# A change to a kernel

A Trainium2 kernel in raw Bass. Each change is traced through the code before it is run; then its result is given, and at the end why.

## The inputs

The reference program's inputs, by name, type and shape:

~~~text
L0_attn_x: float32 [2, 1024, 128]
L0_attn_W_attn: float32 [128, 384]
L0_attn_b_attn: float32 [384]
L0_attn_W_proj: float32 [128, 128]
L0_attn_b_proj: float32 [128]
L0_ffn_weight: float32 [128, 128]
L0_ffn_ln_gamma: float32 [128]
L0_ffn_ln_beta: float32 [128]
L1_attn_Wq: float32 [1024, 128]
L1_attn_Wk: float32 [256, 128]
L1_attn_Wv: float32 [256, 128]
L1_attn_Wo: float32 [128, 1024]
L1_ffn_W_lin: float32 [128, 128]
L1_ffn_b_lin: float32 [128]
L1_ffn_gate_w: float32 [8, 128]
L1_ffn_left: float32 [8, 128, 4]
L1_ffn_right: float32 [8, 4, 128]
~~~

## The kernel

This version passes the check below. Parts that the changes do not touch are left out, as marked.

~~~python
from contextlib import ExitStack
import concourse.bass as bass
from concourse import mybir
F32 = mybir.dt.float32
BF16 = mybir.dt.bfloat16
F32R = mybir.dt.float32r
ALU = mybir.AluOpType
ACT = mybir.ActivationFunctionType
AX = mybir.AxisListType
RED = bass.bass_isa.ReduceOp
P = 128
B, T, C = 2, 1024, 128
NT = B * T // P
TPB = T // P
SPAN = 512
NSPAN = B * T // SPAN
TPS = SPAN // P
H0, D0 = 16, 8
GH = 4
NG = H0 // GH
GROUPS = [(b, g) for b in range(B) for g in range(NG)]
VW = 16
ALIBI_ROWS = 4
PRODUCTS = [(0, 0), (0, 1), (0, 2), (1, 0), (1, 1), (2, 0)]
MAX_K = ALIBI_ROWS + len(PRODUCTS) * D0
EXP_K = MAX_K + 3
HALF = P // 2
PAIRS = GH // 2
STRIP = 32
H1, KV1, D1 = 16, 4, 64
HPG = H1 // KV1
# ... lines 32 to 34 left out
PROJ_OF = [range(0, 4), range(4, 8), range(8, PROJ), range(0)]
V_BY_ACT = 0
SIN_SLOTS, TURN_SLOTS = 3, 4
E1, R1, TOPK = 8, 4, 2
# ... lines 39 to 45 stand in the diff
    WCOLS[_name] = (_at, _at + _n)
    _at += _n
NW = _at
FRONT, MID = WCOLS["bv"][0], WCOLS["q1"][0]
CCOLS = {}
_at = 0
for _name, _n in [("cos", T), ("sin", T), ("decay", H1 * P), ("qdec", QT * P), ("kdec", H1),
                  ("blkdec", 2 * QT)]:
    CCOLS[_name] = (_at, _at + _n)
    _at += _n
NC_ = _at
UNITS = [(0, [(0, 0, 512)]), (0, [(1, 1, 384), (3, 3, 128)]), (0, [(2, 2, 256)]),
         (1, [(0, 4, 512)]), (1, [(1, 4, 512)]), (1, [(2, 4, 512)]), (1, [(3, 4, 512)]),
         (1, [(4, 4, 512)]), (1, [(5, 5, 384), (7, 7, 128)]), (1, [(6, 6, 256)])]
# ... lines 60 to 110 stand in the diff
        def sb(name, shape, dt=F32, c=ctx):
            return c.enter_context(nc.sbuf_tensor(name, shape, dt))
        def sem(name):
            return ctx.enter_context(nc.semaphore(name))
        PS = ctx.enter_context(nc.psum_tensor("PS", [P, 8, 512], F32))
        x_sb = sb("x_sb", [P, NT, C])
        w_sb = sb("w_sb", [P, NW])
        c_sb = sb("c_sb", [P, NC_])
        right_sb = sb("right_sb", [E1 * R1, C])
        W = {n: w_sb[:, a:b] for n, (a, b) in WCOLS.items()}
        K = {n: c_sb[:, a:b] for n, (a, b) in CCOLS.items()}
        xn = sb("xn", [P, NT, C])
        xnT = sb("xnT", [P, B * T])
# ... lines 124 to 127 left out
        rstd2 = sb("rstd2", [P, NT])
        l0 = ExitStack()
        xn2T = sb("xn2T", [P, B * T], c=l0)
        split = ExitStack()
        part_a = sb("part_a", [P, 2, 3, T], BF16, split)
# ... lines 133 to 137 left out
        mrow = sb("mrow", [3 * GH, 2, T], BF16, l0)
        y = xnT[:, T:2 * T].rearrange("p (a n c) -> p a n c", n=TPS, c=C)
        yT = xn[:, TPB:NT, :].rearrange("p (a n) c -> p a (n c)", a=2)
        wq_a, wq_b, wq_c = xn[:, 0, :], xn[:, 1, :], W["ffn0"]
        vaug = sb("vaug", [P, NT, H0, VW], F32, l0)
        q_op = sb("q_op", [P, OP_SLOTS, PAIRS, T], BF16, l0)
        k_op = sb("k_op", [P, OP_SLOTS, PAIRS, T], BF16, l0)
        ops = (q_op, k_op)
        prob = sb("prob", [P, P_SLOTS, GH, SPAN], F32, l0)
# ... lines 147 to 160 stand in the diff
        twT = xn[0:E1 * R1, TPB:NT, :].rearrange("p (s n) c -> p s (n c)", s=2)
        oT = sb("oT", [P, 2, QT, SPAN], F32, l1)
        fT = sb("fT", [P, SPAN], F32, l1)
        vdec = sb("vdec", [P, 2, KV1, HPG, D1], F32, l1)
# ... lines 165 to 184 left out
        kept, top, col = of_spare(NT, 2 * E1), of_spare(NT, 8), of_spare(3, NT)
# ... lines 186 to 188 left out
        s_front, s_mid = sem("s_front"), sem("s_mid")
        s_pick = sem("s_pick")
        s_masks = sem("s_masks")
        s_big = sem("s_big")
# ... lines 193 to 195 left out
        s_std = sem("s_std")
        s_xn = sem("s_xn")
        fillA, freeA = sem("fillA"), sem("freeA")
# ... lines 199 to 202 left out
        s_left = sem("s_left")
        s_unit, s_unit_used = sem("s_unit"), sem("s_unit_used")
        s_scr = [sem(f"s_scr{i}") for i in range(B)]
        s_scr_fixed = sem("s_scr_fixed")
        s_rstd2 = sem("s_rstd2")
# ... lines 208 to 210 left out
        s_gmax = sem("s_gmax")
        s_gall = sem("s_gall")
        s_ffn = sem("s_ffn")
        s_clip = sem("s_clip")
        s_item = sem("s_item")
        s_used = [sem(f"s_used{i}") for i in range(2)]
        s_rmax, s_split, s_mpart = sem("s_rmax"), sem("s_split"), sem("s_mpart")
        s_mop = [sem(f"s_mop{i}") for i in range(2)]
        s_st = sem("s_st")
        s_exp = sem("s_exp")
        s_tri = sem("s_tri")
        s_pv = sem("s_pv")
        s_acc = sem("s_acc")
        s_out = sem("s_out")
        s_glx = sem("s_glx"); s_ex = sem("s_ex"); s_tw = sem("s_tw")
# ... lines 226 to 232 left out
        s_sc, s_sm = sem("s_sc"), sem("s_sm")
        s_kv = sem("s_kv")
        s_state, s_faded = sem("s_state"), sem("s_faded")
        s_o, s_oT = sem("s_o"), sem("s_oT")
# ... lines 237 to 243 stand in the diff
        def all_used(engine, n):
            for parity in range(2):
                engine.wait_ge(s_used[parity], (n - parity + 1) // 2)
        def part_of(m, a):
            i, n = divmod(m, 2)
            b, half = divmod(i, 2)
# ... lines 250 to 300 left out
        OP_EACH = 16 * 4
        SCR_EACH = 16 * 2 * len(PRODUCTS)
        @block.sync
        def _(sp):
# ... lines 305 to 312 stand in the diff
            sp.dma_start(w_sb[:, FRONT:MID], w[:, FRONT:MID]).then_inc(s_mid, 16)
            for b in range(B):
                sp.dma_start(q_scr[b, :, 0:ALIBI_ROWS, :], alibi_q).then_inc(s_scr_fixed, 16)
                for r0, r1, k0 in ((0, ALIBI_ROWS, 0), (MAX_K, EXP_K, ALIBI_ROWS)):
                    rows = alibi_k[k0:k0 + r1 - r0].rearrange("(o r) t -> o r t", o=1)
                    sp.dma_start(k_scr[b, :, r0:r1, :], rows.broadcast_to([H0, r1 - r0, T])).then_inc(s_scr_fixed, 16)
            def store_parts(b):
                for a in range(3):
                    for n in range(2):
                        sp.wait_ge(s_part[a], NSPAN * b + n + 3)
                        for j, product in enumerate(PRODUCTS):
                            if product[n] == a:
                                at = ALIBI_ROWS + D0 * j
                                sp.dma_start((q_scr, k_scr)[n][b, :, at:at + D0, :], parts[b][:, n, a, :]).then_inc(s_scr[b], 16)
            def load_ops(n):
                b, g = GROUPS[n]
                slot = n % OP_SLOTS
                if n >= OP_SLOTS:
                    sp.wait_ge(s_st, GH * NU * (n - OP_SLOTS + 1))
                if n == 1:
                    sp.wait_ge(s_scr_fixed, 16 * 3 * B)
                if n == 1 or n == NG:
                    sp.wait_ge(s_scr[b], SCR_EACH)
                for odd in range(2):
# ... lines 337 to 362 stand in the diff
                    return
                for m in ms:
                    n = PROJ * i + m
                    sp.wait_ge(s_pj_free, PJ_at[("p", i, m)] + 1)
                    if n >= TURN_SLOTS:
                        wait_rotated(sp, n - TURN_SLOTS + 1)
                    for odd in range(2):
                        sp.dma_start(turned[odd:P:2, n % TURN_SLOTS, :], by_sin[1 - odd:P:2, n % SIN_SLOTS, :]).then_inc(s_turned[n % TURN_SLOTS], 16)
            def store_out(i):
                sp.wait_ge(s_pj_free, PJ_at[("back", i)] + 1)
                sp.dma_start(ot[:, TPS * i:TPS * i + TPS, :], x_sb[:, TPS * i:TPS * i + TPS, :]).then_inc(s_out, 16)
# ... lines 374 to 382 left out
        def _(pe):
            mm, tr = nc.tensor.matmul, nc.tensor.transpose
# ... lines 385 to 399 left out
            for i in FIRST:
                pe.wait_ge(s_xn, TPS * (i + 1))
# ... lines 402 to 412 left out
            def item(k):
                kind, n, u = ITEMS[k]
                if k >= 2:
                    used(pe, k - 2)
# ... lines 417 to 450 stand in the diff
                    o = PS[:, ring:ring + 2, :]
                    if kind == "yt":
                        pe.wait_ge(s_acc, 1 + 2 * NG)
                        for m in range(2):
# ... lines 455 to 472 left out
                    else:
                        if kind == "xn2T":
                            pe.wait_ge(s_xn2, TPB * (n + 1))
                        else:
                            pe.wait_ge(s_xn, NT + TPB * (n + 1))
                        for j in range(TPB):
# ... lines 479 to 494 stand in the diff
                        pe.wait_ge(s_exp, k - ST_BANKS + 1)
                at = 0
                for j, i0, nn in UNITS[u][1]:
                    for h in heads:
                        rows = rows_of(h, EXP_K)
# ... lines 500 to 504 left out
            def pv(s):
                n, u = divmod(s, NU)
                b, g = GROUPS[n]
                half, segs = UNITS[u]
                pe.wait_ge(s_exp, GH * (s + 1))
# ... lines 510 to 512 left out
                at = 0
                for j, i0, nn in segs:
                    c0 = P * i0 - SPAN * half
                    for h in range(GH):
                        last = mm(PS[STRIP * h:STRIP * h + VW, 7, c0:c0 + nn], vaug[:, TPB * b + j, g * GH + h, :],
                                  prob[:, s % P_SLOTS, h, at:at + nn], start=(j == 0),
# ... lines 519 to 555 stand in the diff
                for half in range(2):
                    if s < NSTEP:
                        scores(s, range(GH // 2 * half, GH // 2 * (half + 1)))
                    for k in (beside[:len(beside) // 2], beside[len(beside) // 2:])[half]:
# ... lines 560 to 562 left out
            pe.wait_ge(s_exp, GH * NSTEP)
            all_used(pe, len(ITEMS))
            pe.wait_ge(s_acc, 1 + 2 * len(GROUPS))
            pe.wait_ge(s_ffn, 1)
            pe.wait_ge(s_clip, B)
            def turn_heads(i, g):
                b, half = divmod(i, 2)
                ps = unit_d(("yt", i, g))
# ... lines 571 to 574 left out
            def outputs_turned(i):
                ps = unit_a(("yT", i))
# ... lines 577 to 580 left out
            def project(i):
                ps = unit_a(("proj", i))
# ... lines 583 to 585 left out
            def back(i):
                pe.wait_ge(freeA, A_at[("proj", i)] + 1)
                ps = unit_d(("back", i))
# ... lines 589 to 607 left out
            def chunk_vk(c):
# ... lines 609 to 611 left out
                ps = bank7(("vk", c))
# ... lines 613 to 617 left out
            def score_pair(c, pr):
# ... lines 619 to 623 left out
                tiles = slice(HPG * pr, HPG * pr + HPG)
                for n, (k_part, q_part) in enumerate(((k_hi, q_hi), (k_hi, q_lo), (k_lo, q_hi))):
                    for q in range(2):
                        rows = slice(D1 * q, D1 * q + D1)
# ... lines 628 to 631 left out
            def mix(c, pr):
                first = c % TPB == 0
# ... lines 634 to 649 left out
            def kv_sums(c):
# ... lines 651 to 656 left out
                for g in range(KV1):
                    pr, q = divmod(g, 2)
                    last = mm(PS[D1 * q:D1 * q + D1, 6, 256 * pr:256 * pr + 256],
                              vk[:, c % 2, KV1 * D1 + D1 * g:KV1 * D1 + D1 * g + D1],
                              vdec[:, c % 2, g, :, :].rearrange("p h e -> p (h e)"), start=True, stop=True,
                              skip_group_check=True)
# ... lines 663 to 693 left out
            def turn_weighted(i):
                ps = bank7(("twT", i))
# ... lines 696 to 740 left out
        def _(v):
            n_dve = [0]
            vec = nc.vector
            def link(ins):
                n_dve[0] += 1
                ins.then_inc(dve, 1)
                v.wait_ge(dve, n_dve[0])
            def note(ins):
                n_dve[0] += 1
                return ins.then_inc(dve, 1)
            def settle():
                v.wait_ge(dve, n_dve[0])
            def moments(b, eps, load=False):
                tiles = range(TPB * b, TPB * b + TPB)
# ... lines 755 to 775 left out
            def left(m):
                v.wait_ge(s_part[0], m + 1)
                vec.scalar_tensor_tensor(out=rest[:, m, :], in0=PS[:, FRONT_BANK[m], :], scalar=W["bk"] if m % 2 else small[:, 7:8],
                                         in1=part_of(m, 0), op0=ALU.add, op1=ALU.subtract).then_inc(s_left, 1)
            def third(m):
                v.wait_ge(s_part[1], m + 1)
                vec.tensor_tensor(part_of(m, 2), rest[:, m, :], part_of(m, 1), ALU.subtract).then_inc(s_part[2], 1)
            moments(0, 1e-5, load=True)
            v.wait_ge(s_front, 16)
            vec.tensor_scalar(W["attn"][:, 0:C], W["attn"][:, 0:C], float(D0) ** -0.5, None, ALU.mult).then_inc(s_wq, 1)
            vec.tensor_scalar(small[:, 7:8], W["bq"], float(D0) ** -0.5, None, ALU.mult).then_inc(s_wq, 1)
# ... lines 787 to 791 left out
                left(m)
                third(m - 1)
            third(NSPAN - 1)
            normalise(1, 1)
# ... lines 796 to 803 stand in the diff
                link(vec.tensor_reduce(small[:, 0:1], W["ffn0"], AX.X, ALU.add, apply_absolute_value=True))
                vec.tensor_reduce(small[:, 1:2], xn2T[:, :], AX.X, ALU.max, apply_absolute_value=True).then_inc(s_gmax, 1)
            def ternary():
                v.wait_ge(s_gall, 2)
# ... lines 808 to 817 left out
                vec.tensor_scalar(wq_c[:, :], wq_b[:, :], small[:, 6:7], None, ALU.mult).then_inc(s_ffn, 1)
            def quantise():
                top_q = 128.0 - 1e-5
                for h in range(B):
                    cs = slice(T * h, T * h + T)
                    link(vec.tensor_scalar(xn2T[:, cs], xn2T[:, cs], small[:, 5:6], top_q, ALU.mult, ALU.min))
                    vec.tensor_scalar(xn2T[:, cs], xn2T[:, cs], -top_q, None, ALU.max).then_inc(s_clip, 1)
            vec.memset(PS[:, 7, :], 0.0).then_inc(s_acc, 1)
            def item(k):
                kind, n, u = ITEMS[k]
                if kind in BY_ACT:
                    return
                v.wait_ge(s_item, k + 1)
# ... lines 831 to 850 stand in the diff
                        if m == 0:
                            note(ins)
                    ins.then_inc(done, 1)
# ... lines 854 to 860 stand in the diff
                    vec.tensor_copy(xnT[:, T * n:T * n + T], both.rearrange("p a c -> p (a c)")).then_inc(done, 1)
# ... lines 862 to 867 stand in the diff
                return vec.tensor_tensor(y[:, i % 2, :, GH * D0 * g:GH * D0 * (g + 1)].rearrange("p n (h d) -> p n h d", d=D0),
                                         ps[:, :, 0:D0].rearrange("p (n h) d -> p n h d", h=GH),
                                         rden[:, g % 2, :].rearrange("p (n h a) -> p n h a", h=GH, a=1)
                                         .broadcast_to([P, TPS, GH, D0]), ALU.mult)
            def add_to_x(i, ps):
                xs = x_sb[:, TPS * i:TPS * i + TPS, :]
# ... lines 874 to 885 stand in the diff
                if s == FFN_STEP:
                    largest()
                if s == FFN_STEP + 2:
                    ternary()
                    quantise()
            def after_attention():
                v.wait_ge(s_big, 48)
# ... lines 893 to 930 left out
            def rope(i, ms):
                if i == NSPAN:
                    return
                for m in ms:
# ... lines 935 to 943 left out
                    dst = kr[:, i % 2, m, :] if m < 2 else qr[:, i % 2, m - 2, :]
                    note(vec.tensor_tensor(dst, PS[:, k % 2, :], K["cos"][:, t], ALU.mult))
                    if n >= SIN_SLOTS:
                        q, slot = divmod(n - SIN_SLOTS, TURN_SLOTS)
# ... lines 948 to 956 left out
            def low_parts(c, pairs):
# ... lines 958 to 961 left out
                for pr in pairs:
# ... lines 963 to 965 left out
                    tiles = slice(HPG * pr, HPG * pr + HPG)
# ... lines 967 to 971 left out
            def advance(c):
# ... lines 973 to 978 left out
                for q in range(2):
                    rows = slice(D1 * q, D1 * q + D1)
                    new = PS[rows, 6, :].rearrange("p (k e) -> p k e", e=D1)
                    dst = state[rows, (c + 1) % 2, :, rows]
# ... lines 983 to 1024 left out
        def _(a):
            sca = nc.scalar
            def wait_a(name):
                k = A_at[name]
                a.wait_ge(fillA, k + 1)
                return PS[:, bank_a(k)[0], :]
# ... lines 1031 to 1034 left out
            bias = (small[:, 7:8], W["bk"])
# ... lines 1036 to 1044 left out
            for m in range(NSPAN):
                a.wait_ge(s_qk, m + 1)
                sca.activation(part_of(m, 0), PS[:, FRONT_BANK[m], :], ACT.Identity, bias=bias[m % 2]).then_inc(s_part[0], 1)
# ... lines 1048 to 1051 left out
            def item(k):
                kind, n, u = ITEMS[k]
                if kind not in BY_ACT:
                    return
                ring = 3 + 2 * (k % 2)
                a.wait_ge(s_item, k + 1)
                if kind == "prep":
                    pair, o = divmod(u, 2)
# ... lines 1060 to 1067 stand in the diff
            for k, (name, i) in enumerate(UB):
                a.wait_ge(s_unit, k + 1)
# ... lines 1070 to 1075 stand in the diff
                             ps.rearrange("p (n h d) -> p n h d", n=TPS, d=D0)).then_inc(s_unit_used, 1)
                else:
                    m = 2 * i + "qk".index(name)
                    a.wait_ge(s_part[2], NSPAN)
                    sca.activation(rest[:, m - NSPAN, :], ps, ACT.Identity, bias=bias[m % 2]).then_inc(s_unit_used, 1)
                    a.wait_ge(s_unit_used, k + 1)
                    sca.copy(part_of(m, 0), rest[:, m - NSPAN, :]).then_inc(s_part[0], 1)
# ... lines 1083 to 1088 left out
            def acc(s):
                n, u = divmod(s, NU)
                if u in (2, 9):
                    a.wait_ge(s_pv, s + 1)
                    half = UNITS[u][0]
# ... lines 1094 to 1096 left out
            for s in range(NSTEP + 1):
# ... lines 1098 to 1108 left out
                        item(k)
                if s:
                    acc(s - 1)
                if s == LN1_STEP:
# ... lines 1113 to 1119 stand in the diff
                    return
                i, ch = divmod(c, TPS)
                t = slice(P * ch, P * ch + P)
                for pr in pairs:
# ... lines 1124 to 1129 left out
                    tiles = slice(HPG * pr, HPG * pr + HPG)
                    sca.copy(q_hi[:, c % 2, tiles, :], qr[:, i % 2, tiles, t]).then_inc(s_hi, 1)
                    if pr == 0:
                        sca.copy(k_hi[:, c % 2, :, :], kr[:, i % 2, :, t]).then_inc(s_hi, 1)
# ... lines 1134 to 1168 left out
            for c in range(NCH):
# ... lines 1170 to 1190 left out
                if c == GATE_CHUNK:
                    a.wait_ge(s_glx, 1)
                    sca.activation(ex[:, :, :], ex[:, :, :], ACT.Exp).then_inc(s_ex, 1)
# ... lines 1194 to 1198 left out
        def _(g_):
            po = nc.gpsimd
            po.memset(vaug[:, :, :, :], 0.0).then_inc(s_vaug, 1)
            g_.wait_ge(s_vaug, 1)
            po.memset(vaug[:, :, :, D0:D0 + 1], 1.0).then_inc(s_vaug, 1)
            for m in range(NSPAN, 2 * NSPAN):
                left = rest[:, m - NSPAN, :]
                g_.wait_ge(s_part[0], m + 1)
                po.tensor_tensor(left, left, part_of(m, 0), ALU.subtract).then_inc(s_left, 1)
                g_.wait_ge(s_part[1], m + 1)
# ... lines 1209 to 1228 stand in the diff
                    g_.wait_ge(s_unit, UB_AT["xnT", SECOND[-1]] + 1)
                po.tensor_scalar(xn[:, j, :], xn[:, j, :], rstd2[:, j:j + 1], None, ALU.mult).then_inc(s_xn2, 1)
            def whole_sums():
                g_.wait_ge(s_gmax, 1)
# ... lines 1233 to 1240 stand in the diff
                        if at == 0:
                            g_.wait_ge(s_exp, GH * (s + 1))
                        blk = prob[:, s % P_SLOTS, :, at:at + P]
# ... lines 1244 to 1251 stand in the diff
                    whole_sums()
            g_.wait_ge(s_acc, 1 + 2 * len(GROUPS))
            g_.wait_ge(s_big, 48)
            po.memset(state[:, :, :, :], 0.0).then_inc(s_zero, 1)
            def rotate(i, ms):
                if i == NSPAN:
                    return
                for m in ms:
                    n = PROJ * i + m
                    g_.wait_ge(s_turned[n % TURN_SLOTS], 32 * (n // TURN_SLOTS + 1))
                    dst, done = (kr[:, i % 2, m, :], s_kr) if m < 2 else (qr[:, i % 2, m - 2, :], s_qr)
                    po.tensor_tensor(dst, dst, turned[:, n % TURN_SLOTS, :], ALU.add).then_inc(done, 1)
# ... lines 1264 to 1306 left out
def _layer_1_constants():
# ... lines 1308 to 1317 left out
    tiles = _tile_heads()
# ... lines 1319 to 1322 left out
    return np.concatenate([parts[n].astype(np.float32) for n in CCOLS], axis=1)
def _layer_0_constants():
    import numpy as np
    bf = lambda v: (v.astype(np.float32).view(np.uint32) >> 16).astype(np.uint16)
    t = np.arange(T)
    coarse, fine = t // 4 * 4, t % 4
    one = np.ones(T)
    k_rows = np.stack([coarse, fine, one, one, one, one, one])
# ... lines 1331 to 1337 stand in the diff
            for j, product in enumerate(PRODUCTS):
                for o in range(2):
                    chosen[D0 * h + d, o, pair, product[o], at + ALIBI_ROWS + D0 * j + d] = 1.0
        for r in range(ALIBI_ROWS):
            chosen[ALIBI_ROWS * h + r, 0, pair, 3, at + r] = 1.0
# ... lines 1343 to 1352 stand in the diff
    from concourse.bass_utils import run_bass_kernel_spmd
    a = {k: np.asarray(v) for k, v in inputs.items()}
    wq, wk, wv, wo = (a["L1_attn_" + n] for n in ("Wq", "Wk", "Wv", "Wo"))
    def paired(wt, heads):
        return wt.reshape(heads, 2, D1 // 2, C).transpose(0, 2, 1, 3).reshape(heads * D1, C)
    heads = _tile_heads().reshape(-1)
    by_tile = lambda wt: wt.reshape(H1, D1, -1)[heads].reshape(H1 * D1, -1)
    col = lambda v: v.reshape(C, 1)
    parts = {
        "ident": np.eye(P, dtype=np.float32), "attn": a["L0_attn_W_attn"], "proj": a["L0_attn_W_proj"], "ffn0": a["L0_ffn_weight"],
        "q1": by_tile(paired(wq, H1)).T, "k1": paired(wk, KV1).T, "v1": wv.T,
        "wo1": by_tile(wo.T).reshape(QT, P, C).transpose(1, 0, 2).reshape(P, QT * C),
        "lin1": a["L1_ffn_W_lin"].T,
# ... lines 1366 to 1372 stand in the diff
        "x_dram": np.ascontiguousarray(a["L0_attn_x"].reshape(B * T, C)),
        "w_dram": np.ascontiguousarray(np.concatenate([parts[n] for n in WCOLS], axis=1)),
        "right_dram": np.ascontiguousarray(a["L1_ffn_right"].reshape(E1 * R1, C)),
        "const_dram": _layer_1_constants(), "alibi_q_dram": q_rows, "alibi_k_dram": k_rows, "masks_dram": masks, "chosen_dram": chosen,
    }
    nc = bacc.Bacc("TRN2", target_bir_lowering=False, num_devices=1)
    args = [nc.dram_tensor(n, v.shape, mybir.dt.from_np(v.dtype), kind="ExternalInput").ap() for n, v in arrays.items()]
    args.append(nc.dram_tensor("out_dram", (B * T, C), F32, kind="ExternalOutput").ap())
# ... lines 1381 to 1383 left out
~~~

## The check

Each version is built for the chip and then run in the instruction-level simulator with its race detector on. The run must end, and the outputs must be finite and agree with the reference within bounds. A version can fail by a data race, a semaphore race, a deadlock, NaN or inf, wrong values, a read of memory that it has not written, or a refusal by the build. The simulator fills memory that was never written with NaN and refuses most reads of bytes that still belong to an earlier tile.

## Change 1, to the kernel above

~~~diff
--- before.py
+++ after.py
@@ -39,7 +39,7 @@
 GL = E1 + E1 * R1
 WCOLS = {}
 _at = 0
-for _name, _n in [("ident", P), ("attn", 3 * C), ("bq", 1), ("bk", 1), ("bv", C), ("lng", 1), ("lnb", 1),
+for _name, _n in [("ident", P), ("attn", 3 * C), ("bq", 1), ("bk", 1), ("bv", 1), ("lng", 1), ("lnb", 1),
                   ("bproj", 1), ("ffn0", C), ("proj", C), ("q1", H1 * D1),
                   ("k1", KV1 * D1), ("v1", KV1 * D1), ("wo1", QT * C), ("lin1", C),
                   ("gl1", GL), ("blin", 1)]:
@@ -60,51 +60,66 @@
 NU = len(UNITS)
 NSTEP = NU * len(GROUPS)
 UNIT_W = [sum(n for _, _, n in segs) for _, segs in UNITS]
-ROUNDS = [[(7, 0, 4, 0)], [(7, 4, 4, 0)], [(6, 0, 4, 0)], [(6, 4, 3, 0), (0, 0, 1, 3)], [(5, 0, 4, 0)],
-          [(5, 4, 2, 0), (1, 0, 2, 2)], [(4, 0, 4, 0)], [(4, 4, 1, 0), (2, 0, 3, 1)], [(3, 0, 4, 0)]]
-MAXIMA = {7: (0, 8), 6: (8, 15), 0: (15, 16), 5: (16, 22), 1: (22, 24), 4: (24, 29), 2: (29, 32), 3: (32, 36)}
-NR = len(ROUNDS)
+DIAGONALS = {0: (3, 1, 0, 2), 3: (4, 5, 6, 7)}
+ROUNDS = [[(i, i, 1, at) for at, i in enumerate(DIAGONALS[0])],
+          [(1, 0, 1, 0), (3, 0, 3, 1)], [(2, 0, 2, 0), (6, 4, 2, 2)],
+          [(i, i, 1, at) for at, i in enumerate(DIAGONALS[3])],
+          [(7, 0, 4, 0)], [(7, 4, 3, 0), (5, 0, 1, 3)], [(5, 1, 4, 0)], [(4, 0, 4, 0)], [(6, 0, 4, 0)]]
+PLACE = {0: 4, 1: 0, 2: 8, 4: 12, 5: 16, 6: 20, 7: 24, 8: 28}
+MAXIMA = [{0: (6, 7, 1), 1: (0, 6, 5), 2: (7, 10, 1), 3: (1, 5, 1)},
+          {4: (24, 28, 1), 5: (19, 24, 1), 6: (28, 33, 1), 7: (12, 19, 1)}]
+NR, NR0 = len(ROUNDS), 3
 NMAX = NR * PAIRS
-NPART = 4 * NR
+MAX_OF = [(p, r) for rs in (range(NR0), range(NR0, NR)) for p in range(PAIRS) for r in rs]
+NPART = 33
 P_SLOTS = 3
 ST_BANKS = 3
 OP_SLOTS = 3
-FIRST_ITEMS = 28
-ITEM_RATE = 2.5
-LEAD = 14
-TAIL_STEP = NSTEP - LEAD - 1
+FIRST_ITEMS = 18
+ITEM_RATE = 5
+SOON, FULL_STEP = 32, 69
 WARM = 6
 def item_stream():
+    finish = [("yt", 0, 0), ("yt", 0, 1), ("yt", 1, 0), ("yT", 0, 0), ("yt", 1, 1), ("proj", 0, 0),
+              ("yT", 1, 0), ("back", 0, 0), ("proj", 1, 0), ("back", 1, 0)]
     out = [("prep", 0, w) for w in range(2 * PAIRS)]
     for n in range(len(GROUPS)):
         for u in range(NMAX):
             out.append(("max", n, u))
             if u == 2 and n:
-                out.append(("turn", n - 1, 0))
-    out += [("xn2T", b, 0) for b in range(B)] + [("turn", len(GROUPS) - 1, 0)]
-    return out, out + [("yt", 0, 0), ("yt", 0, 1), ("yt", 1, 0), ("yT", 0, 0), ("yt", 1, 1), ("proj", 0, 0),
-                       ("yT", 1, 0), ("back", 0, 0), ("proj", 1, 0), ("back", 1, 0), ("xn1T", 0, 0)]
-MAIN_ITEMS, ITEMS = item_stream()
+                out.append(("turn", n - 1, 1))
+            if u == NR0 * PAIRS + 2:
+                out.append(("turn", n, 0))
+            if u == 5 and n in (NG - 1, NG):
+                out.append(("xn2T", n - NG + 1, 0))
+            if n > NG and u % 2 and (n, u) >= (NG + 1, 3) and finish:
+                out.append(finish.pop(0))
+            if (n, u) == (NG + 2, 15):
+                out.append(("xn1T", 0, 0))
+    return out + [("turn", len(GROUPS) - 1, 1)]
+ITEMS = item_stream()
 PREP = 2 * PAIRS
-TURN_AT = {n: k for k, (kind, n, _) in enumerate(ITEMS) if kind == "turn"}
+TURN_AT = {(n, u): k for k, (kind, n, u) in enumerate(ITEMS) if kind == "turn"}
 ITEM_AT = {(kind, n): k for k, (kind, n, u) in enumerate(ITEMS) if u == 0}
-LAST_MAX = {n: k for k, (kind, n, u) in enumerate(ITEMS) if kind == "max" and u == NMAX - 1}
+LAST_MAX = {(n, u >= NR0 * PAIRS): k for k, (kind, n, u) in enumerate(ITEMS)
+            if kind == "max" and u in (NR0 * PAIRS - 1, NMAX - 1)}
 BY_ACT = ("prep", "turn")
 TRI = []
 for _s in range(NSTEP):
     TRI.append((TRI[-1] if TRI else 0) + sum(i0 == j for j, i0, _ in UNITS[_s % NU][1]))
-TAIL = len(ITEMS) - len(MAIN_ITEMS)
-LN1_STEP = TAIL_STEP + TAIL
+PACED = [k for k, (kind, _, _) in enumerate(ITEMS) if kind in ("prep", "max", "turn")]
 def items_of_step(s):
     def upto(s):
-        return min(len(MAIN_ITEMS), FIRST_ITEMS + int(ITEM_RATE * s), (s + LEAD) * len(MAIN_ITEMS) // NSTEP) \
-            + (TAIL if s == NSTEP - 1 else min(TAIL - 1, max(0, s - TAIL_STEP)))
+        n = len(PACED)
+        n_paced = min(n, FIRST_ITEMS + ITEM_RATE * s, SOON + max(0, s - 2) * (n - SOON) // (FULL_STEP - 2))
+        return PACED[n_paced] if n_paced < n else len(ITEMS)
     return range(upto(s - 1) if s else 0, upto(s))
 def step_of(k):
     return next(s for s in range(NSTEP) if k in items_of_step(s))
 X2_STEP = NU
-FFN_STEP = step_of(len(MAIN_ITEMS) - 1) + 1
-SPLIT_STEP = {step_of(k): n for n, k in LAST_MAX.items()}
+FFN_STEP = step_of(ITEM_AT["xn2T", 1]) + 1
+LN1_STEP = step_of(ITEM_AT["back", 1]) + 1
+SPLIT_STEP = {at: step_of(k) for at, k in LAST_MAX.items()}
 def build(nc, x, w, wright, consts, alibi_q, alibi_k, masks, chosen, out):
     alibi_q, alibi_k, masks, chosen = (v.bitcast(BF16) for v in (alibi_q, alibi_k, masks, chosen))
     with ExitStack() as ctx:
@@ -147,14 +162,15 @@
         sT = sb("sT", [P, 2, SPAN], F32, l0)
         rden = sb("rden", [P, 2, TPS * GH], F32, l0)
         pmax = sb("pmax", [P, GH, NPART], F32, l0)
+        dneg = sb("dneg", [P, GH, TPS], F32, l0)
         rmax = sb("rmax", [P, GH, TPB], F32, l0)
         rleft = sb("rleft", [P, 2, GH, TPB], F32, l0)
         mpart = sb("mpart", [P, TPB, GH, 3], BF16, l0)
         masks_sb = sb("masks_sb", [P, 2, P], BF16, l0)
         ident_b, causal_b = masks_sb[:, 0, :], masks_sb[:, 1, :]
-        small = sb("small", [P, 8], F32, l0)
-        pick = sb("pick", [STRIP, 2, PAIRS, 4, P], BF16, l0)
-        fixed = sb("fixed", [STRIP, T], BF16, l0)
+        small = sb("small", [P, 9], F32, l0)
+        pick = sb("pick", [P, 2, PAIRS, 4, P], BF16, l0)
+        fixed = sb("fixed", [P, T], BF16, l0)
         l0.close()
         l1 = ExitStack()
         faded = xn[:, 0:QT, :]
@@ -237,7 +253,7 @@
         RA, RD = [], []
         FIRST = range(NSPAN // B)
         SECOND = range(NSPAN // B, NSPAN)
-        UB = [("xnT", i) for i in SECOND] + [(name, i) for i in SECOND for name in "qk"] + [("v", i) for i in range(NSPAN)]
+        UB = [("xnT", i) for i in SECOND] + [(name, i) for i in SECOND for name in "qk"] + [("v", i) for i in range(NSPAN)] + [("bias", 0)]
         UB_AT = {n: k for k, n in enumerate(UB)}
         def used(engine, k):
             engine.wait_ge(s_used[k % 2], k // 2 + 1)
@@ -305,8 +321,9 @@
             xt = x.rearrange("(n p) c -> p n c", p=P)
             for i in range(NSPAN):
                 sp.dma_start(x_sb[:, TPS * i:TPS * i + TPS, :], xt[:, TPS * i:TPS * i + TPS, :]).then_inc(s_x[i], 16)
+                if i == 0:
+                    sp.dma_start(w_sb[:, 0:FRONT], w[:, 0:FRONT]).then_inc(s_front, 16)
                 if i == 1:
-                    sp.dma_start(w_sb[:, 0:FRONT], w[:, 0:FRONT]).then_inc(s_front, 16)
                     sp.dma_start(pick[:, :, :, :].rearrange("p o q a c -> p (o q a c)"), chosen[:, 0:16 * P]).then_inc(s_pick, 16)
                     sp.dma_start(fixed[:, :], chosen[:, 16 * P:]).then_inc(s_pick, 16)
             sp.dma_start(masks_sb[:, :, :], masks).then_inc(s_masks, 16)
@@ -337,26 +354,31 @@
                     for op, scr, rows in ((q_op, q_scr, MAX_K), (k_op, k_scr, EXP_K)):
                         src = scr[b, GH * g + odd:GH * g + GH:2, :, :].rearrange("h r t -> r h t")
                         sp.dma_start(op[rows_of(odd, rows), slot, :, :], src).then_inc(s_op[slot], 16)
-            def load_m(n):
+            def load_m(n, half):
                 slot = n % OP_SLOTS
-                used(sp, TURN_AT[n])
+                cs = slice(SPAN * half, SPAN * half + SPAN)
+                used(sp, TURN_AT[n, half])
                 for h in range(GH):
                     at = rows_of(h, 0).start + MAX_K
-                    sp.dma_start(q_op[at:at + 3, slot, h // 2, :],
-                                 mrow[3 * h:3 * h + 3, n % 2, :]).then_inc(s_mop[n % 2], 16)
+                    sp.dma_start(q_op[at:at + 3, slot, h // 2, cs],
+                                 mrow[3 * h:3 * h + 3, n % 2, cs]).then_inc(s_mop[n % 2], 16)
             store_parts(0)
             load_ops(1)
+            load_m(0, 0)
             load_ops(2)
-            load_m(0)
             store_parts(1)
+            load_m(0, 1)
+            load_m(1, 0)
+            load_m(1, 1)
             sp.dma_start(w_sb[:, MID:], w[:, MID:]).then_inc(s_big, 16)
-            sp.dma_start(c_sb[:, :], consts).then_inc(s_big, 16)
-            sp.dma_start(right_sb[:, :], wright).then_inc(s_big, 16)
-            load_m(1)
             for n in range(2, len(GROUPS)):
+                load_m(n, 0)
                 if n + 1 < len(GROUPS):
                     load_ops(n + 1)
-                load_m(n)
+                load_m(n, 1)
+                if n == 2:
+                    sp.dma_start(c_sb[:, :], consts).then_inc(s_big, 16)
+                    sp.dma_start(right_sb[:, :], wright).then_inc(s_big, 16)
             ot = out.rearrange("(n p) c -> p n c", p=P)
             def turn_halves(i, ms):
                 if i == NSPAN:
@@ -417,34 +439,31 @@
                 ring = 3 + 2 * (k % 2)
                 if kind == "prep":
                     pair, o = divmod(u, 2)
-                    rows = slice(0, GH * D0)
                     for a in (3, 0, 1, 2):
                         if a < 3:
                             pe.wait_ge(s_part[a], o + 3)
                         for half in range(2):
                             cs = slice(SPAN * half, SPAN * half + SPAN)
-                            last = mm(PS[:, ring + half, :], pick[:, o, pair, a, :], fixed[:, cs] if a == 3 else part_a[rows, o, a, cs],
+                            last = mm(PS[:, ring + half, :], pick[:, o, pair, a, :], fixed[:, cs] if a == 3 else part_a[:, o, a, cs],
                                       start=(a == 3), stop=(a == 2), skip_group_check=True)
                     last.then_inc(s_item, 1)
                 elif kind == "max":
                     slot = n % OP_SLOTS
-                    pair, r = divmod(u, NR)
+                    pair, r = MAX_OF[u]
                     if n == 0 and r == 0:
                         for w_ in range(2 * pair, 2 * pair + 2):
                             used(pe, w_)
                     elif u == 0:
                         pe.wait_ge(s_op[slot], OP_EACH * (n // OP_SLOTS + (slot > 0)))
-                    diagonal = [at + nb - 1 for i, j, nb, at in ROUNDS[r] if j + nb == i + 1]
                     for t, (i, j, nb, at) in enumerate(ROUNDS[r]):
                         for odd in range(2):
                             rows = rows_of(odd, MAX_K)
                             last = mm(PS[:, ring + odd, P * at:P * (at + nb)], q_op[rows, slot, pair, P * i:P * i + P],
-                                      k_op[rows, slot, pair, P * j:P * (j + nb)], start=(t == 0), stop=not diagonal,
+                                      k_op[rows, slot, pair, P * j:P * (j + nb)], start=(t == 0), stop=(r not in DIAGONALS),
                                       skip_group_check=True)
-                    for odd in range(2 if diagonal else 0):
-                        first, step = diagonal[0], diagonal[-1] - diagonal[0] or 1
-                        o = PS[:, ring + odd, :].rearrange("p (b c) -> p b c", c=P)[:, first:diagonal[-1] + 1:step, :]
-                        last = mm(o, ident_b, causal_b.rearrange("p (o c) -> p o c", o=1).broadcast_to([P, len(diagonal), P]),
+                    for odd in range(2 if r in DIAGONALS else 0):
+                        last = mm(PS[:, ring + odd, :].rearrange("p (b c) -> p b c", c=P), ident_b,
+                                  causal_b.rearrange("p (o c) -> p o c", o=1).broadcast_to([P, TPS, P]),
                                   start=False, stop=True, skip_group_check=True)
                     last.then_inc(s_item, 1)
                 elif kind != "turn":
@@ -479,16 +498,16 @@
                             last = tr(o[:, j // TPS, P * (j % TPS):P * (j % TPS) + P], xn[:, TPB * n + j, :], W["ident"])
                     last.then_inc(s_item, 1)
                 else:
-                    pe.wait_ge(s_mpart, n + 1)
+                    pe.wait_ge(s_mpart, 2 * n + u + 1)
                     o = PS[0:3 * GH, ring, :].bitcast(BF16)
-                    for i in range(TPB):
-                        last = tr(o[:, P * i:P * i + P], mpart[:, i, :, :].rearrange("p h a -> p (h a)"), ident_b)
+                    for i in range(TPS):
+                        last = tr(o[:, P * i:P * i + P], mpart[:, TPS * u + i, :, :].rearrange("p h a -> p (h a)"), ident_b)
                     last.then_inc(s_item, 1)
             def scores(s, heads):
                 n, u = divmod(s, NU)
                 slot = n % OP_SLOTS
-                if u == 0 and heads[0] == 0:
-                    pe.wait_ge(s_mop[n % 2], 16 * GH * (n // 2 + 1))
+                if u in (0, 3) and heads[0] == 0:
+                    pe.wait_ge(s_mop[n % 2], 16 * GH * (n // 2 * 2 + (1 if u == 0 else 2)))
                 for h in heads:
                     k = GH * s + h
                     if k >= ST_BANKS:
@@ -519,37 +538,48 @@
                                   stop=(u in (2, 9)), skip_group_check=True)
                     at += nn
                 last.then_inc(s_pv, 1)
-            def unit_b(k):
+            def unit_b(k, part):
                 if k >= len(UB):
                     return
                 name, i = UB[k]
-                if k >= 3:
-                    pe.wait_ge(s_unit_used, k - 2)
                 ps = PS[:, k % 3, :]
-                if k == 0:
-                    pe.wait_ge(s_left, NSPAN)
+                tiles = range(TPS // 2 * part, TPS // 2 * (part + 1))
+                cols = slice(SPAN // 2 * part, SPAN // 2 * (part + 1))
+                if part == 0:
+                    if k == 0:
+                        pe.wait_ge(s_left, NSPAN)
+                    if k >= 3:
+                        pe.wait_ge(s_unit_used, k - 2)
+                    if name == "xnT":
+                        pe.wait_ge(s_xn, TPS * (i + 1))
+                    elif name == "bias":
+                        pe.wait_ge(s_mid, 16)
+                    elif i in SECOND:
+                        pe.wait_ge(s_unit_used, UB_AT["xnT", i] + 1)
                 if name == "xnT":
-                    pe.wait_ge(s_xn, TPS * (i + 1))
-                    for j in range(TPS):
+                    for j in tiles:
                         last = tr(ps[:, P * j:P * j + P], xn[:, TPS * i + j, :], W["ident"])
+                elif name == "v":
+                    for j in tiles:
+                        last = mm(ps[:, P * j:P * j + P], xnT[:, SPAN * i + P * j:SPAN * i + P * j + P],
+                                  W["attn"][:, 2 * C:3 * C], start=True, stop=True)
+                elif name == "bias":
+                    if part == 0:
+                        return
+                    last = mm(ps[:, 0:1], W["proj"], W["bv"], start=True, stop=True)
                 else:
-                    if i in SECOND:
-                        pe.wait_ge(s_unit_used, UB_AT["xnT", i] + 1)
-                    if name == "v":
-                        pe.wait_ge(s_mid, 16)
-                        for j in range(TPS):
-                            mm(ps[:, P * j:P * j + P], xnT[:, SPAN * i + P * j:SPAN * i + P * j + P],
-                               W["attn"][:, 2 * C:3 * C], start=True, stop=False, skip_group_check=True)
-                            last = mm(ps[:, P * j:P * j + P], W["ident"], W["bv"], start=False, stop=True,
-                                      skip_group_check=True)
-                    else:
-                        cols = slice(C * "qk".index(name), C * "qk".index(name) + C)
-                        last = mm(ps, W["attn"][:, cols], xnT[:, SPAN * i:SPAN * i + SPAN], start=True, stop=True)
-                last.then_inc(s_unit, 1)
+                    n = "qk".index(name)
+                    last = mm(ps[:, cols], W["attn"][:, C * n:C * n + C],
+                              xnT[:, SPAN * i + cols.start:SPAN * i + cols.stop], start=True, stop=True)
+                if part == 1:
+                    last.then_inc(s_unit, 1)
+            n_piece = 0
             for k in items_of_step(0):
                 item(k)
-                if k >= PREP:
-                    unit_b(k - PREP)
+                for _ in range(2 if k >= PREP else 0):
+                    unit_b(*divmod(n_piece, 2))
+                    n_piece += 1
+            assert n_piece >= 2 * len(UB)
             pe.wait_ge(s_unit_used, len(UB))
             for s in range(NSTEP + 1):
                 beside = items_of_step(s) if 0 < s < NSTEP else ()
@@ -796,8 +826,6 @@
             link(vec.tensor_tensor(rstd2[:, :], rstd[:, :], rstd[:, :], ALU.mult))
             link(vec.tensor_tensor(rstd2[:, :], rstd2[:, :], mv[:, :, 1], ALU.mult))
             vec.tensor_scalar(std[:, :], rstd2[:, :], 1e-3, None, ALU.add).then_inc(s_var, 1)
-            v.wait_ge(s_std, B + 1)
-            vec.reciprocal(rstd2[:, :], rstd2[:, :]).then_inc(s_rstd2, 1)
             def largest():
                 for b in range(B):
                     used(v, ITEM_AT["xn2T", b])
@@ -831,20 +859,13 @@
                 ring, done = 3 + 2 * (k % 2), s_used[k % 2]
                 both = PS[:, ring:ring + 2, :]
                 if kind == "max":
-                    pair, r = divmod(u, NR)
-                    vec.tensor_reduce(pmax[:, 2 * pair:2 * pair + 2, 4 * r:4 * r + 4],
-                                      both.rearrange("p a (b c) -> p a b c", c=P), AX.X, ALU.max).then_inc(done, 1)
-                    if u == NMAX - 1:
-                        used(v, k)
-                        if n:
-                            v.wait_ge(s_mpart, n)
-                        for i, (a, b_) in MAXIMA.items():
-                            last = vec.tensor_reduce(rmax[:, :, i], pmax[:, :, a:b_], AX.X, ALU.max, negate=True)
-                            if i != 3:
-                                note(last)
-                        settle()
-                        last.then_inc(s_rmax, 1)
-                        v.wait_ge(s_rmax, n + 1)
+                    pair, r = MAX_OF[u]
+                    of_pair = slice(2 * pair, 2 * pair + 2)
+                    dst = pmax[:, of_pair, PLACE[r]:PLACE[r] + TPS] if r in PLACE else dneg[:, of_pair, :]
+                    vec.tensor_reduce(dst, both.rearrange("p a (b c) -> p a b c", c=P), AX.X, ALU.max,
+                                      negate=(r not in PLACE)).then_inc(done, 1)
+                    if (n, 0) in LAST_MAX and k in (LAST_MAX[n, 0], LAST_MAX[n, 1]):
+                        maxima(n, int(k == LAST_MAX[n, 1]), k)
                 elif kind == "yt":
                     for m in range(2):
                         ins = normalise_heads(n, 2 * u + m, both[:, m, :])
@@ -854,7 +875,7 @@
                 elif kind == "yT":
                     vec.tensor_copy(yT[:, n % 2, :], both[:, 0, :]).then_inc(done, 1)
                 elif kind == "proj":
-                    vec.tensor_scalar(sT[:, n % 2, :], both[:, 0, :], W["bproj"], None, ALU.add).then_inc(done, 1)
+                    vec.tensor_scalar(sT[:, n % 2, :], both[:, 0, :], small[:, 8:9], None, ALU.add).then_inc(done, 1)
                 elif kind == "back":
                     add_to_x(n, both[:, 0, :]).then_inc(done, 1)
                 elif kind == "xn1T":
@@ -862,6 +883,24 @@
                 elif kind == "xn2T":
                     vec.tensor_scalar(xn2T[:, T * n:T * n + T], both.rearrange("p a c -> p (a c)"), W["lng"], W["lnb"],
                                       ALU.mult, ALU.add).then_inc(done, 1)
+            def maxima(n, half, k):
+                used(v, k)
+                if k:
+                    used(v, k - 1)
+                if n:
+                    v.wait_ge(s_mpart, 2 * n + half - 1)
+                if half == 0:
+                    note(vec.tensor_reduce(pmax[:, :, 32], pmax[:, :, 10:12], AX.X, ALU.max))
+                for i, (a, b_, step) in MAXIMA[half].items():
+                    last = vec.tensor_reduce(rmax[:, :, i], pmax[:, :, a:b_:step], AX.X, ALU.max, negate=True)
+                    if half == 1 or i != 3:
+                        note(last)
+                if half == 1:
+                    settle()
+                    last = vec.tensor_tensor(rmax[:, :, TPS:], rmax[:, :, TPS:], dneg[:, :, :], ALU.min)
+                last.then_inc(s_rmax, 1)
+                v.wait_ge(s_rmax, 2 * n + half + 1)
+                settle()
             def normalise_heads(i, g, ps):
                 ps = ps.rearrange("p (m w) -> p m w", w=STRIP)
                 link(vec.reciprocal(rden[:, g % 2, :], ps[:, :, D0]))
@@ -874,12 +913,15 @@
                 return vec.tensor_tensor(xs, ps.rearrange("p (n c) -> p n c", n=TPS), xs, ALU.add)
             for k in items_of_step(0):
                 item(k)
+            v.wait_ge(s_std, B + 1)
+            vec.reciprocal(rstd2[:, :], rstd2[:, :]).then_inc(s_rstd2, 1)
             for s in range(NSTEP + 1):
                 if 0 < s < NSTEP:
                     for k in items_of_step(s):
                         item(k)
                 if s == LN1_STEP:
-                    all_used(v, len(ITEMS) - 1)
+                    for i in FIRST:
+                        used(v, ITEM_AT["back", i])
                     moments(0, 1e-5)
                 if s == LN1_STEP + 1:
                     normalise(0, B + 1)
@@ -1060,8 +1102,9 @@
                     sca.copy(ops[o][:, 0, pair, :], PS[:, ring:ring + 2, :].rearrange("p a t -> p (a t)")).then_inc(s_used[k % 2], 1)
                 else:
                     if n >= 2:
-                        a.wait_ge(s_mop[n % 2], 16 * GH * (n // 2))
-                    sca.copy(mrow[:, n % 2, :], PS[0:3 * GH, ring, :].bitcast(BF16)).then_inc(s_used[k % 2], 1)
+                        a.wait_ge(s_mop[n % 2], 16 * GH * (n // 2 * 2 - 1 + u))
+                    sca.copy(mrow[:, n % 2, SPAN * u:SPAN * u + SPAN],
+                             PS[0:3 * GH, ring, :].bitcast(BF16)[:, 0:SPAN]).then_inc(s_used[k % 2], 1)
             for k in items_of_step(0)[:PREP]:
                 item(k)
             root(B, rstd2)
@@ -1070,6 +1113,8 @@
                 ps = PS[:, k % 3, :]
                 if name == "xnT":
                     sca.copy(xnT[:, SPAN * i:SPAN * i + SPAN], ps).then_inc(s_unit_used, 1)
+                elif name == "bias":
+                    sca.activation(small[:, 8:9], ps[:, 0:1], ACT.Identity, bias=W["bproj"]).then_inc(s_unit_used, 1)
                 elif name == "v":
                     a.wait_ge(s_vaug, 2)
                     sca.copy(vaug[:, TPS * i:TPS * i + TPS, :, 0:D0],
@@ -1113,7 +1158,7 @@
                     root(B + 1, tiles=range(TPB))
             for i in SECOND:
                 sca.copy(yT[:, i % 2, :], wait_a(("yT", i))).then_inc(freeA, 1)
-                sca.activation(sT[:, i % 2, :], wait_a(("proj", i)), ACT.Identity, bias=W["bproj"]).then_inc(freeA, 1)
+                sca.activation(sT[:, i % 2, :], wait_a(("proj", i)), ACT.Identity, bias=small[:, 8:9]).then_inc(freeA, 1)
             a.wait_ge(s_big, 48)
             def high_parts(c, pairs):
                 if c == NCH:
@@ -1209,20 +1254,26 @@
                 g_.wait_ge(s_left, m + 1)
                 po.tensor_tensor(part_of(m, 2), left, part_of(m, 1), ALU.subtract).then_inc(s_part[2], 1)
             n_split = [0]
-            def split_maxima(n):
+            def split_maxima(n, half):
                 def link(ins):
                     n_split[0] += 1
                     ins.then_inc(s_split, 1)
                     g_.wait_ge(s_split, n_split[0])
-                mp = mpart[:, :, :, :].rearrange("p i h a -> p h i a")
-                g_.wait_ge(s_rmax, n + 1)
+                tiles = slice(TPS * half, TPS * half + TPS)
+                mp = mpart[:, tiles, :, :].rearrange("p i h a -> p h i a")
+                whole, left0, left1 = rmax[:, :, tiles], rleft[:, 0, :, tiles], rleft[:, 1, :, tiles]
+                g_.wait_ge(s_rmax, 2 * n + half + 1)
                 if n:
-                    used(g_, TURN_AT[n - 1])
-                link(po.tensor_copy(mp[:, :, :, 0], rmax[:, :, :]))
-                link(po.tensor_tensor(rleft[:, 0], rmax[:, :, :], mp[:, :, :, 0], ALU.subtract))
-                link(po.tensor_copy(mp[:, :, :, 1], rleft[:, 0]))
-                link(po.tensor_tensor(rleft[:, 1], rleft[:, 0], mp[:, :, :, 1], ALU.subtract))
-                po.tensor_copy(mp[:, :, :, 2], rleft[:, 1]).then_inc(s_mpart, 1)
+                    used(g_, TURN_AT[n - 1, half])
+                link(po.tensor_copy(mp[:, :, :, 0], whole))
+                link(po.tensor_tensor(left0, whole, mp[:, :, :, 0], ALU.subtract))
+                link(po.tensor_copy(mp[:, :, :, 1], left0))
+                link(po.tensor_tensor(left1, left0, mp[:, :, :, 1], ALU.subtract))
+                po.tensor_copy(mp[:, :, :, 2], left1).then_inc(s_mpart, 1)
+            def split_at(s):
+                for (n, half), at in SPLIT_STEP.items():
+                    if at == s:
+                        split_maxima(n, half)
             def normalise_again(j):
                 if j == 0:
                     g_.wait_ge(s_rstd2, 1)
@@ -1233,8 +1284,8 @@
                 po.partition_all_reduce(small[:, 2:3], small[:, 0:1], P, RED.add).then_inc(s_gall, 1)
                 po.partition_all_reduce(small[:, 3:4], small[:, 1:2], P, RED.max).then_inc(s_gall, 1)
             for s in range(NSTEP):
-                if s == 0 and 0 in SPLIT_STEP:
-                    split_maxima(SPLIT_STEP[0])
+                if s == 0:
+                    split_at(0)
                 at = 0
                 for j, i0, nn in UNITS[s % NU][1]:
                     if i0 == j:
@@ -1244,8 +1295,8 @@
                         po.affine_select(out=blk, in_=blk, compare_op=ALU.is_ge, fill=0.0, base=0,
                                          pattern=[[0, GH], [1, P]], channel_multiplier=-1).then_inc(s_tri, 1)
                     at += nn
-                if s and s in SPLIT_STEP:
-                    split_maxima(SPLIT_STEP[s])
+                if s:
+                    split_at(s)
                 if X2_STEP <= s < X2_STEP + NT:
                     normalise_again(s - X2_STEP)
                 if s == FFN_STEP:
@@ -1331,7 +1382,7 @@
     q_rows = np.stack([[s * one, s * one, -s * coarse, -s * fine] for s in 0.5 ** np.arange(1, H0 + 1)])
     row = np.arange(P)
     masks = np.stack([np.eye(P), np.where(row[None, :] > row[:, None], -1e30, 0.0)], axis=1)
-    chosen = np.zeros((STRIP, 2, PAIRS, 4, P))
+    chosen = np.zeros((P, 2, PAIRS, 4, P))
     for h in range(GH):
         pair, at = h // 2, HALF * (h % 2)
         for d in range(D0):
@@ -1343,10 +1394,10 @@
             chosen[ALIBI_ROWS * GH + r, 1, pair, 3, at + r] = 1.0
         for r in range(3):
             chosen[ALIBI_ROWS * (GH + 1) + r, 1, pair, 3, at + MAX_K + r] = 1.0
-    fixed = np.zeros((STRIP, T))
+    fixed = np.zeros((P, T))
     fixed[0:ALIBI_ROWS * GH] = q_rows[0:GH].reshape(-1, T)
     fixed[ALIBI_ROWS * GH:ALIBI_ROWS * (GH + 1) + 3] = k_rows
-    return bf(q_rows), bf(k_rows), bf(masks), bf(np.concatenate([chosen.reshape(STRIP, -1), fixed], axis=1))
+    return bf(q_rows), bf(k_rows), bf(masks), bf(np.concatenate([chosen.reshape(P, -1), fixed], axis=1))
 def kernel(**inputs):
     import numpy as np
     import concourse.bacc as bacc
@@ -1366,7 +1417,7 @@
         "gl1": np.concatenate([a["L1_ffn_gate_w"].T, a["L1_ffn_left"].transpose(1, 0, 2).reshape(C, E1 * R1)], axis=1),
         "bq": col(a["L0_attn_b_attn"][:C]), "bk": col(a["L0_attn_b_attn"][C:2 * C]),
         "bproj": col(a["L0_attn_b_proj"]), "lng": col(a["L0_ffn_ln_gamma"]), "lnb": col(a["L0_ffn_ln_beta"]),
-        "blin": col(a["L1_ffn_b_lin"]), "bv": np.broadcast_to(a["L0_attn_b_attn"][2 * C:], (P, C)),
+        "blin": col(a["L1_ffn_b_lin"]), "bv": col(a["L0_attn_b_attn"][2 * C:]),
     }
     q_rows, k_rows, masks, chosen = _layer_0_constants()
     arrays = {
~~~

### Trace

1. Inventory, in diff order.
 - `bv` column 128→1; later columns move.
 - New ROUNDS, PLACE, MAXIMA, MAX_OF; items re-paced, `turn` split into halves.
 - `dneg` added, `small` 8→9, `pick`/`fixed` declared on 128 partitions.
 - UB gains `("bias", 0)`.
 - SP: `s_front` load earlier, `load_m` by half (s_mop), s_big loads later.
 - PE: prep with K=128, causal add over four blocks, half transposes, u=3 wait, units in two parts, no `bv` matmul in the v units.
 - DVE: reciprocal moved, `maxima`, proj bias `small[:, 8:9]`, narrower LN1 wait.
 - ACT: half mrow copies, bias unit. Pool: `split_maxima(n, half)`. Host arrays resized.

2. Columns. FRONT = 128+384+2 = 514. bv 514, lng 515, lnb 516, bproj 517, ffn0 518, proj 646, q1 = MID = 774. The host passes `col(...)` for bv, one column. All fp32 starts stay 4-byte aligned.

3. Maxima coverage. Round 0 fills columns 4..7 (diagonals of tiles 3,1,0,2); round 1 fills 0 (tile 1) and 1..3 (tile 3); round 2 fills 8,9 (tile 2) and 10,11 (tile 6, j=4,5). Slice (0,6,5) takes 0 and 5: tile 1. Tile 2 takes 7..9, tile 3 takes 1..4. Rounds 4..8 give tile 7 12..18, tile 5 19..23, tile 4 24..27, tile 6 28..31, plus column 32 = max(10,11). Complete, none foreign. `dneg` holds negated diagonals 4..7 in order; `ALU.min` of negated maxima is right.

4. Are these ordered on DVE? `maxima` waits `used(v, k)` and `used(v, k - 1)`, so both parities are finished. Half 1 notes every reduce and does `settle()` before the min. In half 0 s_rmax rides on the i=3 reduce, issued last; the Trainium skill states VectorE's queue is strict FIFO and that engine-attached updates fire on completion, with a DRAIN before the next op. DVE then waits s_rmax and settles before touching pmax again.

5. Pacing. 4 preps + 144 max + 16 turns = 164 paced. upto: s=0 18, s=1 23, s=2 28, s=3 33, s=4 35, then about 1.97 a step, 162 at s=68 and 164 at 69. Group 0 starts at paced 4, group n≥1 at 23+20(n-1).

6. Step 0, is there a cycle at turn(0,0)? It is item 13; the last max of half 0 is item 9. Pool runs `split_at(0)` before any triangle of step 0, after its residual loop, which needs units 0..5. PE issues two pieces after each of items 4..12: 18 pieces, units 0..8. So the split can run. After item 13 comes unit 9, after item 14 unit 10 (bias), and item 15 is the first that waits `used(13)`. ACT's turn follows its UB loop of 11 units, all issued by then. 28 pieces meet the assert's 22. No cycle.

7. Can PE wait for a split that sits behind its own unissued scores? Pool splits after the triangles of that step, which wait `s_exp`.
 - (0,1): last max paced 22, step 1; turn 26, step 2.
 - (1,0): 29 in step 3, turn 33 in step 4.
 - Middle groups: four apart at about two a step, so a later step.
 - (7,1): 162 and 163, both step 69. `beside` has two items; max goes after heads 0..1, turn after heads 2..3. All of scores(69) is issued before the s_mpart wait, so exp and the triangle can finish. ACT's exp/item order is in left-out lines; the printed PE order creates no cycle.

8. s_mop: may different increments meet one odd wait? Each half adds 64. Scores u=0 wait for 64(2⌊n/2⌋+1), while `load_m(n,1)` starts after turn(n,1). Those turns fall at steps 2, 10, 20, 30, 41, …; the u=0 waits at 0, 10, 20, 30, 40. At 10, 20 and 30 the scores of heads 0..1 precede the items on PE, so the odd wait is passed before the second half's DMAs exist. The ACT wait 64(2⌊n/2⌋-1+u) is exactly the count of `load_m(n-2,u)`. Ordered.

9. SP order. load_ops(3) waits s_st 40 (steps 0..9) and follows turn(2,0) at step 14; max group 3 first needs it at paced 63, step 19. turn(7,0) is at step 64 for scores step 70; turn(7,1) at 69 for step 73. load_m(n,1) writes columns 512.. while u=0..2 read queries of half 0 only; s_st covers slot reuse before load_m(3,·).

10. mpart, rmax. Split (n,h) waits 2n+h+1 on s_rmax and the turn of (n-1,h). DVE waits 2n+h-1 on s_mpart, the count of split (n-1,h). Halves are disjoint columns.

11. Finishing items. yt(0,0) comes after paced 107, step 41, needing acc through score step 39. pv placement is left out; the `NSTEP + 1` loop and `acc(s - 1)` fit. xn2T(0) and (1) are at steps 22 and 32; Pool has normalised 8 tiles by 17 and 16 by 25. FFN_STEP 33. back(1) step 51, LN1_STEP 52, normalise 53; xn1T step 58. No reversed wait.

12. PSUM. Two-part units use `start=True` without accumulating across parts, so clearing bits does no harm. Round matmuls start at t=0, later disjoint columns overwrite, then the causal add accumulates over all four written blocks. Bias goes to bank 10%3=1; `pe.wait_ge(s_unit_used, len(UB))` precedes scores.

13. Prep with 128 rows: `pick` and `fixed` are zero-filled on the host, and part_a holds 128 channels, so extra rows add zero. The per-partition bytes of pick do not change.

14. Bias: W_projᵀ·bv + bproj equals adding bv to V, as softmax rows sum to one after the division. PE waits s_mid; ACT waits s_unit; DVE's proj follows PE's wait on s_unit_used.

15. Does a layer-1 tile overwrite `small[:, 8:9]` before ACT's SECOND projections? `small` is in l0, whose space l1 reuses; W["bproj"] was not. It lies about 1.8 KiB after sT, which is itself live in that tail. The l1 layout is partly left out, so this remains a risk without evidence of a fault.

16. Moved reciprocal: ACT's root comes after its preps, before UB; DVE waits after step 0, Pool needs it at step 10. Harmless.

17. No fault followed from the printed lines. The riskiest new access is `small[:, 8:9]` in the tail, whose first read is closed by `pe.wait_ge(s_unit_used, len(UB))`; its later lifetime is only partly visible. The closest ordering, s_mop at steps 10, 20, 30, is closed by scores preceding items. The forecast is a pass.

Verdict before the run: it passes the check (chance of passing: 71 in 100).

### Result

The version failed with a semaphore race.

~~~text
SemaphoreRace: SP (I-218) increments semaphore 147:s_mop1 from 448 to 464 and is not ordered after PE (I-2662)'s wait for it >= 448, which can be met by SP (I-213) (incremented it to 400), SP (I-214) (incremented it to 416), SP (I-215) (incremented it to 432), SP (I-216) (incremented it to 448) and also by SP (I-214) (incremented it to 416), SP (I-215) (incremented it to 432), SP (I-216) (incremented it to 448) and this update: on hardware the wait may pass after either.
~~~

## Trying a fix

PE's wait for `s_mop1` >= 448 is the `u == 0` wait of group 7, 64 * (6 + 1). SP I-218 is an increment of `load_m(7, 1)`, released by `TURN_AT[7, 1]`. That turn is the last paced item, index 163, and `upto(69)` includes it, so PE issues it in step 69, before the wait in step 70. In groups 4 to 6 turn(n, 1) falls at steps 41, 51 and 61, after the wait; step 8 of the trace left group 7 out. The half argument of `load_m` with one shared semaphore set this off. The second half's increments must follow the first half's: SP can wait for that count before issuing them, which covers every group without new semaphores. The ACT waits on `s_mop` gain the same order.

~~~diff
--- before.py
+++ after.py
@@ -359,4 +359,6 @@
                 cs = slice(SPAN * half, SPAN * half + SPAN)
                 used(sp, TURN_AT[n, half])
+                if half:
+                    sp.wait_ge(s_mop[n % 2], 16 * GH * (n // 2 * 2 + 1))
                 for h in range(GH):
                     at = rows_of(h, 0).start + MAX_K
~~~

When SP reaches the new wait for group 7 it has issued exactly 28 DMAs on `s_mop1`, so 448 needs all of them. I-218 then follows every increment that PE's wait counts. The wait needs only DMAs already issued, so it adds no cycle. The same total holds for each earlier group. The remaining risk is a second fault hidden so far, such as the lifetime of `small[:, 8:9]` or an order in left-out lines. Chance of passing: 82 in 100.

The patched version passed the check.

The run confirms that no race is left that the check finds; the patched version was not run on a chip. The patch cures the fault. In groups 0 to 6 the second half was already released only after PE's wait had seen the first half land, so there the new wait adds no order that was missing. Only in group 7 does it keep the two halves from being in flight together. "The second half's increments must follow the first half's" is too strict: following PE's wait would do as well.

## Why change 1 failed

An increment beyond the awaited count is safe when ordered after the wait or after the increments counted. The Trainium skill's DMA page warns of two in-flight DMAs sharing a semaphore. Before the change, ACT's wait for load n−2 stood before load n's release. On a chip the scores could read rows of `q_op` not yet landed; likely rare, since the loads are five steps apart, and not run.

The trace in hindsight. Step 8 went wrong. It asked the right question, then listed "Those turns fall at steps 2, 10, 20, 30, 41, …" and closed with "Ordered". The ellipsis assumed that the spacing of ten steps continues. Group 7 has no following group: its second turn comes directly after the last max, at paced 163 instead of 166, and `FULL_STEP` = 69 forces it into step 69.

Step 7 had already put that turn in step 69, and step 9 wrote "turn(7,1) at 69 for step 73", checking it only against the u=3 reader. Setting 69 beside the u=0 wait at step 70 would have shown the race.

Step 8's reason for the ACT waits, that the count matches, was also insufficient. They were already protected: ACT first waits for PE's turn, by `a.wait_ge(s_item, k + 1)`, and PE issues that turn after its u=3 wait on both halves of group n−2. Step 17 repeats step 8's error by naming only steps 10, 20 and 30.

To carry over. When one load is split into two halves that count on one semaphore, check for every group, the last included, that the second half's DMAs cannot be issued before either the wait on the first half has passed or the first half has landed.
